# A change to a kernel

A Trainium2 kernel in raw Bass. Each change is traced through the code before it is run; then its result is given, and at the end why.

## The inputs

From the reference program:

~~~python
kernel_name = 'mk_seq_preln_d1_jaxref_r4_a4c478'
~~~

The reference program's inputs, by name, type and shape:

~~~text
L0_attn_x: float32 [1, 4096, 256]
L0_attn_q_w: float32 [256, 256]
L0_attn_q_b: float32 [256]
L0_attn_k_w: float32 [256, 256]
L0_attn_k_b: float32 [256]
L0_attn_v_w: float32 [256, 256]
L0_attn_v_b: float32 [256]
L0_attn_conv_w: float32 [256, 1, 3]
L0_attn_conv_b: float32 [256]
L0_attn_out_w: float32 [256, 256]
L0_attn_out_b: float32 [256]
L0_ffn_fast_b: float32 [16, 16]
L0_ffn_w_fc: float32 [1024, 256]
L0_ffn_w_proj: float32 [256, 1024]
L0_ffn_u: float32 [1024, 16]
L0_ffn_v: float32 [16, 256]
L0_ffn_gate: float32 []
~~~

## The kernel

This version passes the check below.

~~~python
import struct
from contextlib import ExitStack
import concourse.bass as bass
from concourse import mybir
F32 = mybir.dt.float32
BF16 = mybir.dt.bfloat16
ALU = mybir.AluOpType
ACT = mybir.ActivationFunctionType
AX_X = mybir.AxisListType.X
P = 128
BANK = 512
LN_EPS = 1e-5
SCALE_MIN = 1e-5
PARTS = 3
Q_PART = (0, 0, 0, 1, 1, 2)
K_PART = (0, 1, 2, 0, 1, 0)
MINUS_ONES = struct.unpack("<f", struct.pack("<I", 0xBF80BF80))[0]
def build_layer(nc, x, q_wT, q_b, k_wT, k_b, v_wT, v_b, conv_w, conv_b, o_wT, o_b,
                fast_bT, w_fc, w_proj, uT, v_lr, gate, ident_f, out):
    N, C = x.shape
    NK = N // 2
    D = 16
    H = C // D
    KC = C // P
    F = w_fc.shape[0]
    FT = F // P
    R = uT.shape[0]
    G = 4
    NG = H // G
    CH = BANK
    NCH = N // CH
    QT = CH // P
    NB = NCH * NG
    KT = NK // P
    SPLIT = len(Q_PART) * D
    ROWS = SPLIT + PARTS
    VW = D + 1
    SC = 1024
    NSC = N // SC
    SK = SC // 2
    ST = SC // P
    LEAD = 4
    SLOTS = 4
    RING = 2 * G
    SCALE = float(D) ** -0.5
    with ExitStack() as ctx:
        queue = {name: [] for name in ("tensor", "vector", "scalar", "gpsimd", "sync")}
        def counter(name):
            return {"sem": ctx.enter_context(nc.semaphore(name)), "count": 0}
        def do(engine, issue, sig=None, by=1):
            queue[engine].append((issue, sig, by))
            if sig is None:
                return None
            sig["count"] += by
            return sig["sem"], sig["count"]
        def wait(engine, *marks):
            for mark in marks:
                if mark is not None:
                    queue[engine].append((lambda e, m=mark: e.wait_ge(m[0], m[1]), None, 0))
        def issue_all(name, e):
            for issue, sig, by in queue[name]:
                ins = issue(e)
                if sig is not None:
                    ins.then_inc(sig["sem"], by)
        def sb(name, shape, dt=F32):
            return ctx.enter_context(nc.sbuf_tensor(name, shape, dt))
        keys = sb("keys", [ROWS, H, NK], BF16)
        queries = sb("queries", [ROWS, SLOTS, G, CH], BF16)
        xnT = sb("xnT", [P, KC, 1 + N])
        values = sb("values", [P, KT, H, VW])
        ring = sb("ring", [P, RING * CH])
        probs = [ring[:, i * CH:(i + 1) * CH] for i in range(RING)]
        qw = sb("qw", [P, KC, C])
        ow = sb("ow", [P, KC, C])
        w1 = sb("w1", [P, KC, F])
        kw, vw = w1[:, 0, 0:KC * C].rearrange("p (k c) -> p k c", k=KC), \
            w1[:, 1, 0:KC * C].rearrange("p (k c) -> p k c", k=KC)
        w2_all = sb("w2_all", [P, FT * C])
        w2 = w2_all[:, :].bitcast(BF16)[:, 0:FT * C].rearrange("p (f c) -> p f c", f=FT)
        w2_scale = sb("w2_scale", [P, C])
        full = sb("full", [P, CH])
        rest = sb("rest", [P, CH])
        part = sb("part", [P, PARTS, CH], BF16)
        r2 = sb("r2", [P, FT * C])
        xds = [r2[:, i * KC * SK:(i + 1) * KC * SK].rearrange("p (k n) -> p k n", k=KC) for i in range(2)]
        oT = sb("oT", [P, CH])
        attn_all = sb("attn_all", [P, 2 * QT * C])
        attn = attn_all[:, 0:QT * C].rearrange("p (t c) -> p t c", t=QT)
        attnT = attn_all[:, QT * C:2 * QT * C].rearrange("p (k n) -> p k n", k=KC)
        x1 = sb("x1", [P, QT, C])
        xs = [b.rearrange("p (t c) -> p t c", t=ST) for b in
              (ring[:, 0:ST * C], ring[:, ST * C:2 * ST * C], w2_all[:, :], attn_all[:, :])]
        relu = sb("relu", [P, BANK])
        mrows = sb("mrows", [P, CH], BF16)
        ow_parts = ow[:, :, :].bitcast(BF16)
        split_sets = ((full[:, :], rest[:, :], [part[:, j, :] for j in range(PARTS)]),
                      (oT[:, :], relu[:, :], [mrows[:, :], ow_parts[:, 0, :], ow_parts[:, 1, :]]))
        maxes = sb("maxes", [P, 2, QT, G, 2])
        slice_maxes = sb("slice_maxes", [P, QT, G, NSC])
        maxs = sb("maxs", [P, QT, G])
        maxr = sb("maxr", [P, QT, G])
        mparts = sb("mparts", [P, QT, P], BF16)
        rden = sb("rden", [P, QT, G])
        stats = sb("stats", [P, NSC * ST, 6])
        meanvar = sb("meanvar", [P, NSC * ST, 2])
        rstd = sb("rstd", [P, NSC * ST])
        shift = sb("shift", [P, NSC * ST])
        half = sb("half", [P, NSC * ST])
        ident = sb("ident", [P, P])
        identb = sb("identb", [P, P], BF16)
        vb_all = sb("vb_all", [P, C])
        ob_all = sb("ob_all", [P, C])
        qb = sb("qb", [P, KC])
        qbs = sb("qbs", [P, KC])
        kb = sb("kb", [P, KC])
        cw = sb("cw", [P, KC, 3])
        cb = sb("cb", [P, KC])
        fbT = sb("fbT", [R, R])
        vlr = sb("vlr", [R, C])
        uTs = x1[0:R, :, :].rearrange("r t c -> r (t c)")
        gcol = sb("gcol", [R, 1])
        low = sb("low", [R, C])
        wstat = sb("wstat", [P, 4])
        psum = [ctx.enter_context(nc.psum_tensor(f"bank{i}", [P, BANK], F32)) for i in range(4, 8)]
        wide = [ctx.enter_context(nc.psum_tensor(f"wide{i}", [P, 2 * BANK], F32)) for i in range(2)]
        score_banks = [0, 1]
        pv_bank, misc_bank = psum[2], psum[3]
        k_parts = nc.dram_tensor("k_parts", [PARTS, C, NK], BF16).ap()
        q_parts = nc.dram_tensor("q_parts", [2, PARTS, P, CH], BF16).ap()
        s_const = counter("s_const")
        s_const2 = counter("s_const2")
        s_x = [counter(f"s_x{i}") for i in range(NSC)]
        s_kout = [counter(f"s_kout{i}") for i in range(2 * NSC)]
        s_kin = [counter(f"s_kin{i}") for i in range(NSC)]
        s_qout = [counter(f"s_qout{i}") for i in range(2)]
        s_qin = [counter(f"s_qin{i}") for i in range(2)]
        s_minus = counter("s_minus")
        s_ow = counter("s_ow")
        s_mrows = counter("s_mrows")
        s_xload = counter("s_xload")
        s_store = counter("s_store")
        s_w = [counter(f"s_w{i}") for i in range(2)]
        s_pool = counter("s_pool")
        s_dve = counter("s_dve")
        s_act = counter("s_act")
        s_pe = counter("s_pe")
        s_max_scores = counter("s_max_scores")
        s_max = counter("s_max")
        s_scores = counter("s_scores")
        s_exp = counter("s_exp")
        s_pv = counter("s_pv")
        def pe(issue, sig=s_pe):
            return do("tensor", issue, sig)
        def matmul(o, lhsT, rhs, start=True, stop=True, sig=None):
            return do("tensor", lambda e: e.matmul(o, lhsT, rhs, start=start, stop=stop), sig)
        def transpose(o, i, eye, sig=None):
            return do("tensor", lambda e: e.transpose(o, i, eye), sig)
        def dve(issue, sig=s_dve):
            return do("vector", issue, sig)
        def act(o, i, func, bias=0.0, scale=1.0, sig=s_act):
            if func is None:
                return do("scalar", lambda e: e.copy(o, i), sig)
            return do("scalar", lambda e: e.activation(o, i, func, bias=bias, scale=scale), sig)
        def pool(issue, sig=s_pool):
            return do("gpsimd", issue, sig)
        def dma(o, i, sig):
            return do("sync", lambda e: e.dma_start(o, i), sig, by=16)
        banks = [p[:, :] for p in psum] + [w[:, j * BANK:(j + 1) * BANK] for w in wide for j in range(2)]
        free = {}
        lent = {"banks": [0, 1, 3], "next": 0}
        def borrow():
            i = lent["banks"][lent["next"] % len(lent["banks"])]
            lent["next"] += 1
            wait("tensor", free.get(i))
            return i, banks[i]
        def give_back(i, reader):
            free[i] = reader
        def load_slice(s):
            return dma(xs[s], x[s * SC:(s + 1) * SC, :].rearrange("(t p) c -> p t c", p=P), s_x[s])
        def contraction(matrix):
            return matrix.rearrange("(k p) c -> p k c", p=P)
        x_loaded = {0: load_slice(0)}
        for dst, src in ((ident[:, :], ident_f), (cw[:, :, :], contraction(conv_w)), (cb[:, :], conv_b),
                         (kw, contraction(k_wT)), (kb[:, :], k_b),
                         (vw, contraction(v_wT)), (vb_all[:, :], v_b.rearrange("(a c) -> a c", a=1).broadcast_to([P, C])),
                         (qw[:, :, :], contraction(q_wT)), (qb[:, :], q_b)):
            consts = dma(dst, src, s_const)
        for s in range(1, NSC):
            x_loaded[s] = load_slice(s)
        for dst, src in ((ob_all[:, :], o_b.rearrange("(a c) -> a c", a=1).broadcast_to([P, C])),
                         (fbT[:, :], fast_bT), (vlr[:, :], v_lr), (uTs, uT),
                         (gcol[:, :], gate.rearrange("(a c) -> a c", a=1).broadcast_to([R, 1]))):
            late_consts = dma(dst, src, s_const2)
        pool(lambda e: e.memset(half[:, :], -0.5))
        pool(lambda e: e.memset(xnT[:, :, 0:1], 0.0))
        pool(lambda e: e.memset(mparts[:, :, :], 0.0))
        pool_consts = pool(lambda e: e.memset(values[:, :, :, D:VW], 1.0))
        wait("gpsimd", pool_consts)
        m = pool(lambda e: e.memset(keys[SPLIT:ROWS, 0, :].bitcast(F32), MINUS_ONES))
        wait("gpsimd", m)
        wait("sync", m)
        minus_ones = dma(keys[SPLIT:ROWS, 1:H, :], keys[SPLIT:ROWS, 0:1, :].broadcast_to([PARTS, H - 1, NK]),
                         s_minus)
        pv_read = dve(lambda e: e.memset(pv_bank[:, :], 0.0))
        aggregated = [None]
        def layer_norm_stats(tiles, t0, ready, stats_read):
            at = slice(t0, t0 + len(tiles))
            wait("vector", ready, aggregated[0])
            for t, tokens in enumerate(tiles):
                mark = dve(lambda e, t=t, tokens=tokens: e.bn_stats(stats[:, t0 + t, :], tokens))
            wait("vector", mark, *stats_read)
            for t in range(t0, t0 + len(tiles)):
                mark = dve(lambda e, t=t: e.bn_aggr(meanvar[:, t, :], stats[:, t, :]))
            aggregated[0] = mark
            wait("gpsimd", mark, pool_consts, *stats_read)
            mark = pool(lambda e: e.tensor_scalar(rstd[:, at], meanvar[:, at, 1], LN_EPS, None, ALU.add))
            wait("gpsimd", mark)
            mark = pool(lambda e: e.tensor_tensor(rstd[:, at], rstd[:, at], half[:, at], ALU.pow))
            wait("gpsimd", mark)
            mark = pool(lambda e: e.tensor_tensor(shift[:, at], meanvar[:, at, 0], rstd[:, at], ALU.mult))
            wait("gpsimd", mark)
            return pool(lambda e: e.tensor_scalar(shift[:, at], shift[:, at], -1.0, None, ALU.mult))
        def normalise(engine, sig, dst, src, t):
            return do(engine, lambda e: e.tensor_scalar(dst, src, rstd[:, t:t + 1], shift[:, t:t + 1],
                                                        ALU.mult, ALU.add), sig)
        split_read = [{"full": None, "parts": None} for _ in split_sets]
        def split(which, bank, ready, bias, scale, engine, sig, store, store_sig, copier=None):
            copier, copier_sig = copier or (engine, sig)
            def rounding(dst, src):
                if copier == "scalar":
                    return lambda e: e.copy(dst, src)
                if copier == "gpsimd":
                    return lambda e: e.tensor_scalar(dst, src, 1.0, 1.0, ALU.mult, ALU.mult)
                return lambda e: e.tensor_copy(dst, src)
            i, b = bank
            whole_t, rest_t, parts = split_sets[which]
            read = split_read[which]
            wait("scalar", ready, read["full"])
            whole = act(whole_t, b, ACT.Identity, bias=bias, scale=scale)
            give_back(i, whole)
            wait(copier, whole, read["parts"])
            first = do(copier, rounding(parts[0], whole_t), copier_sig)
            wait(engine, first)
            m = do(engine, lambda e: e.tensor_tensor(rest_t, whole_t, parts[0], ALU.subtract), sig)
            wait(copier, m)
            second = do(copier, rounding(parts[1], rest_t), copier_sig)
            wait(engine, second)
            third = do(engine, lambda e: e.tensor_tensor(parts[2], rest_t, parts[1], ALU.subtract), sig)
            for j, mark in enumerate((first, second, third)):
                wait("sync", mark)
                stored = dma(store(j), parts[j], store_sig)
            read["full"], read["parts"] = third, stored
            return stored
        norm_ready = {}
        normalised = []
        xs_read = [None] * NSC
        xd_read, xd_ready = [None, None], [None, None]
        xnT_ready, k_ready = [], []
        def stats_of_slice(s):
            norm_ready[s] = layer_norm_stats([xs[s][:, t, :] for t in range(ST)], s * ST, x_loaded[s], ())
        def normalise_slice(s):
            wait("scalar", norm_ready[s])
            wait("gpsimd", norm_ready[s])
            for t in range(ST):
                tokens, col = xs[s][:, t, :], s * ST + t
                if t % 2:
                    mark = act(tokens, tokens, ACT.Identity, bias=shift[:, col:col + 1], scale=rstd[:, col:col + 1])
                else:
                    mark = normalise("gpsimd", s_pool, tokens, tokens, col)
                normalised.append(mark)
        def turn_slice(s):
            for half_slice in range(ST // QT):
                tiles = range(half_slice * QT, (half_slice + 1) * QT)
                wait("tensor", consts, *[normalised[s * ST + t] for t in tiles])
                for k in range(KC):
                    i, bank = borrow()
                    for j, t in enumerate(tiles):
                        m = transpose(bank[:, j * P:(j + 1) * P], xs[s][:, t, k * P:(k + 1) * P], ident[:, :], s_pe)
                    wait("scalar", m)
                    at = 1 + s * SC + half_slice * BANK
                    got = act(xnT[:, k, at:at + BANK], bank, None)
                    give_back(i, got)
            xs_read[s] = m
            xnT_ready.append(got)
        v_ready = None
        def convolve(s):
            xd = xds[s % 2]
            wait("vector", xnT_ready[s], xd_read[s % 2], consts, pool_consts)
            for k in range(KC):
                tap = [xnT[:, k, s * SC + i:s * SC + i + 2 * SK - 1:2] for i in range(3)]
                m = dve(lambda e, k=k, a=tap[1]: e.tensor_scalar(xd[:, k, :], a, cw[:, k, 1:2], cb[:, k:k + 1],
                                                                 ALU.mult, ALU.add))
                for i in (0, 2):
                    wait("vector", m)
                    m = dve(lambda e, k=k, i=i, a=tap[i]: e.scalar_tensor_tensor(
                        out=xd[:, k, :], in0=a, scalar=cw[:, k, i:i + 1], in1=xd[:, k, :],
                        op0=ALU.mult, op1=ALU.add))
            xd_ready[s % 2] = m
        def keys_of_slice(s):
            xd = xds[s % 2]
            wait("tensor", xd_ready[s % 2])
            for c in range(KC):
                bank = borrow()
                for k in range(KC):
                    m = matmul(bank[1], kw[:, k, c * P:(c + 1) * P], xd[:, k, :], start=(k == 0),
                               stop=(k == KC - 1), sig=s_pe)
                on_vector = c == 0 and s < 2
                engine, sig = ("vector", s_dve) if on_vector else ("gpsimd", s_pool)
                stored = split(c, bank, m, kb[:, c:c + 1], 1.0, engine, sig,
                               lambda j, c=c: k_parts[j, c * P:(c + 1) * P, s * SK:(s + 1) * SK], s_kout[2 * s + c],
                               copier=None if on_vector else ("scalar", s_act))
                wait("sync", stored)
                hs = c * (H // KC)
                for i, j in enumerate(K_PART):
                    m = dma(keys[i * D:(i + 1) * D, hs:hs + H // KC, s * SK:(s + 1) * SK],
                            k_parts[j, c * P:(c + 1) * P, s * SK:(s + 1) * SK].rearrange("(h d) n -> d h n", d=D),
                            s_kin[s])
            k_ready.append(m)
        def values_of_slice(s, beside=0):
            nonlocal v_ready
            xd = xds[s % 2]
            for pair in range(SK // P // 2):
                i, bank = borrow()
                for j in range(2):
                    if j:
                        early_maxima(beside)
                    o, kt = bank[:, j * C:(j + 1) * C], pair * 2 + j
                    for k in range(KC):
                        m = matmul(o, xd[:, k, kt * P:(kt + 1) * P], vw[:, k, :], start=(k == 0),
                                   stop=(k == KC - 1), sig=s_pe)
                xd_read[s % 2] = m
                kt = s * (SK // P) + pair * 2
                v = values[:, kt:kt + 2, :, 0:D]
                wait("scalar", m)
                m = act(v, bank.rearrange("p (t h d) -> p t h d", t=2, h=H), None)
                give_back(i, m)
                wait("gpsimd", m, consts)
                v_ready = pool(lambda e, v=v: e.tensor_tensor(
                    v, v, vb_all[:, :].rearrange("p (h d) -> p h d", d=D).unsqueeze(1).broadcast_to([P, 2, H, D]),
                    ALU.add))
                early_maxima(beside)
        q_ready = {}
        q_stored = {}
        scores_mark = {}
        q_rows_ready = {}
        unit = {"n": 0, "max": []}
        tile = {"n": 0, "exp": []}
        quad_done = []
        oT_read = attn_read = relu_read = mrows_read = None
        def queries_of(pair, engine="gpsimd", sig=s_pool, copier=None):
            c, hc, par, slot = pair // KC, pair % KC, pair % 2, (2 * pair) % SLOTS
            bank = borrow()
            wait("tensor", xnT_ready[c * CH // SC])
            for k in range(KC):
                m = matmul(bank[1], qw[:, k, hc * P:(hc + 1) * P], xnT[:, k, 1 + c * CH:1 + (c + 1) * CH],
                           start=(k == 0), stop=(k == KC - 1), sig=s_pe)
            wait("sync", q_ready.get(pair - 2))
            wait("scalar", qbs_ready)
            stored = split(0, bank, m, qbs[:, hc:hc + 1], SCALE, engine, sig,
                           lambda j: q_parts[par, j, :, :], s_qout[par], copier)
            wait("sync", stored, scores_mark.get(2 * pair - SLOTS + 1))
            for i, j in enumerate(Q_PART):
                m = dma(queries[i * D:(i + 1) * D, slot:slot + 2, :, :].rearrange("d b g n -> d (b g) n"),
                        q_parts[par, j, :, :].rearrange("(h d) n -> d h n", d=D), s_qin[par])
            q_ready[pair] = m
        def max_scores(b, q, g, at, j):
            n = unit["n"]
            bank = wide[n % 2]
            if b == 0:
                g, key_at, ready, over = g + j, at * SK, k_ready[at], slice_maxes[:, q, g:g + 2, at]
            else:
                key_at, ready, over = at * (NK // 2) + j * BANK, None, maxes[:, b % 2, q, g, at:at + 1]
            if j == 0:
                wait("tensor", q_ready[b // 2], ready)
                if n >= 2:
                    wait("tensor", unit["max"][n - 2])
            m = matmul(bank[:, j * BANK:(j + 1) * BANK], queries[0:SPLIT, b % SLOTS, g, q * P:(q + 1) * P],
                       keys[0:SPLIT, b % NG * G + g, key_at:key_at + BANK], sig=s_max_scores if j else None)
            if j == 1:
                unit["n"] += 1
                wait("vector", m, maxes_read[b % 2])
                read = bank[:, :].rearrange("p (j n) -> p j n", j=2) if b == 0 else bank[:, :]
                unit["max"].append(dve(lambda e: e.tensor_reduce(over, read, AX_X, ALU.max), s_max))
        oT_ready = attn_ready = None
        def max_units(b):
            if b == 0:
                return [(b, q, g, s, j) for s in range(NSC) for q in range(QT) for g in range(0, G, 2) for j in range(2)]
            return [(b, q, g, h, j) for q in range(QT) for g in range(G) for h in range(2) for j in range(2)]
        mparts_read = None
        maxes_read = [None, None]
        maxs_read = None
        def split_max(b):
            nonlocal maxs_read
            cols = mparts[:, :, :].rearrange("p t (g w) -> p t g w", g=G)
            mx = maxes[:, b % 2, :, :, :]
            wait("vector", unit["max"][-1], maxs_read)
            if b == 0:
                m = dve(lambda e: e.tensor_reduce(maxs[:, :, :], slice_maxes[:, :, :, :], AX_X, ALU.max))
            else:
                maxes_read[b % 2] = m = dve(lambda e: e.tensor_tensor(maxs[:, :, :], mx[:, :, :, 0], mx[:, :, :, 1],
                                                                      ALU.max))
            wait("gpsimd", mparts_read)
            left = maxs
            for j in range(PARTS):
                wait("gpsimd", m)
                m = pool(lambda e, j=j, a=left: e.tensor_scalar(cols[:, :, :, j], a[:, :, :], 1.0, 1.0,
                                                                ALU.mult, ALU.mult))
                if j < PARTS - 1:
                    wait("gpsimd", m)
                    m = pool(lambda e, j=j, a=left: e.tensor_tensor(maxr[:, :, :], a[:, :, :], cols[:, :, :, j],
                                                                    ALU.subtract))
                    left = maxr
            maxs_read = m
            return m
        def place_max(b, ready):
            nonlocal mparts_read
            i, bank = borrow()
            turned = bank[:, 0:BANK // 2].bitcast(BF16)
            wait("tensor", ready, identb_ready)
            for q in range(QT):
                m = transpose(turned[:, q * P:(q + 1) * P], mparts[:, q, :], identb[:, :], s_pe)
            mparts_read = m
            wait("scalar", m, q_rows_ready.get(b - 1, mrows_read))
            m = act(mrows[:, :], turned, None)
            give_back(i, m)
            wait("sync", m, scores_mark.get(b - SLOTS))
            for g in range(G):
                m = dma(queries[SPLIT:ROWS, b % SLOTS, g, :], mrows[32 * g:32 * g + PARTS, :], s_mrows)
            q_rows_ready[b] = m
        def score_tile(b, kt, g):
            n, head = tile["n"], b % NG * G + g
            tile["n"] += 1
            in_use = score_banks if b < NB - 1 else score_banks + [4, 5, 6, 7]
            i = in_use[n % len(in_use)]
            bank = banks[i]
            if kt == 0 and g == 0:
                wait("tensor", q_rows_ready[b], minus_ones)
            wait("tensor", free.get(i))
            m = matmul(bank, keys[0:ROWS, head, kt * P:(kt + 1) * P], queries[0:ROWS, b % SLOTS, g, :],
                       sig=s_scores)
            scores_mark[b] = m
            wait("scalar", m)
            if n < RING:
                wait("scalar", xs_read[n * CH // (ST * C)])
            else:
                wait("scalar", quad_done[n // G - 2])
            tile["exp"].append(act(probs[n % RING], bank, ACT.Exp, sig=s_exp))
            free[i] = tile["exp"][-1]
        def times_v(step):
            nonlocal pv_read
            b, kt = step // KT, step % KT
            wait("tensor", tile["exp"][G * step + G - 1], v_ready)
            if kt == 0:
                wait("tensor", pv_read)
            for g in range(G):
                m = matmul(pv_bank[32 * g:32 * g + VW, :], values[:, kt, b % NG * G + g, :],
                           probs[(G * step + g) % RING], start=(kt == 0), stop=(kt == KT - 1),
                           sig=s_pv if g == G - 1 else None)
            quad_done.append(m)
        def copy_sums():
            nonlocal pv_read, oT_ready
            wait("scalar", quad_done[-1], oT_read)
            oT_ready = pv_read = act(oT[:, :], pv_bank[:, :], None)
        def divide_sums(b):
            nonlocal oT_read, attn_ready
            i, bank = borrow()
            wait("tensor", oT_ready)
            for q in range(QT):
                m = transpose(bank[:, q * P:(q + 1) * P], oT[:, q * P:(q + 1) * P], ident[:, :], s_pe)
            oT_read = m
            sums = bank.rearrange("p (t g w) -> p t g w", t=QT, g=G)
            wait("vector", m, attn_read)
            m = dve(lambda e: e.reciprocal(rden[:, :, :], sums[:, :, :, D]))
            wait("vector", m)
            at = b % NG * G * D
            attn_ready = dve(lambda e: e.tensor_tensor(
                attn[:, :, at:at + G * D].rearrange("p t (g d) -> p t g d", g=G), sums[:, :, :, 0:D],
                rden[:, :, :].unsqueeze(3).broadcast_to([P, QT, G, D]), ALU.mult))
            give_back(i, attn_ready)
        w_ready = {}
        def ternary(w, t1, t2, ready, scaled=True):
            wait("gpsimd", ready)
            steps = [lambda e: e.tensor_scalar(t1, w, wstat[:, 1:2], None, ALU.is_gt),
                     lambda e: e.tensor_scalar(t2, w, wstat[:, 2:3], None, ALU.is_lt),
                     lambda e: e.tensor_tensor(t1, t1, t2, ALU.subtract),
                     lambda e: e.tensor_tensor(t1, t1, w, ALU.subtract),
                     lambda e: e.tensor_tensor(w, w, t1, ALU.add)]
            if scaled:
                steps.append(lambda e: e.tensor_scalar(w, w, wstat[:, 0:1], None, ALU.mult))
            for issue in steps:
                m = pool(issue)
                wait("gpsimd", m)
            return m
        def scales(w, width, ready):
            wait("vector", ready, wstat_read[0])
            m = dve(lambda e: e.tensor_reduce(wstat[:, 3:4], w, AX_X, ALU.add, apply_absolute_value=True))
            wait("vector", m)
            m = dve(lambda e: e.tensor_scalar(wstat[:, 0:1], wstat[:, 3:4], 1.0 / width, SCALE_MIN,
                                              ALU.mult, ALU.max))
            wait("vector", m)
            dve(lambda e: e.tensor_scalar(wstat[:, 1:2], wstat[:, 0:1], 0.5, None, ALU.mult))
            return dve(lambda e: e.tensor_scalar(wstat[:, 2:3], wstat[:, 0:1], -0.5, None, ALU.mult))
        wstat_read = [None]
        def ffn_weights():
            i, bank = borrow()
            wait("tensor", late_consts)
            m = matmul(bank[0:R, 0:C], fbT[:, :], vlr[:, :], sig=s_pe)
            wait("vector", m, late_consts)
            low_ready = dve(lambda e: e.tensor_scalar(low[:, :], bank[0:R, 0:C], gcol[:, 0:1], None, ALU.mult))
            give_back(i, low_ready)
            yield
            tmp = [None, None]
            def hidden_rows(f):
                base = f % 2 * 3 * C
                w, t1, t2 = (r2[:, base + i * C:base + (i + 1) * C] for i in range(3))
                wait("sync", xd_read[0], xd_read[1], tmp[f % 2])
                m = dma(w, w_fc[f * P:(f + 1) * P, :], s_w[f % 2])
                wstat_read[0] = ternary(w, t1, t2, scales(w, C, m))
                return w, wstat_read[0]
            following = hidden_rows(0)
            yield
            for f in range(FT):
                (w, m), following = following, hidden_rows(f + 1) if f + 1 < FT else None
                i, bank = borrow()
                wait("tensor", m, low_ready)
                for k in range(KC):
                    o = bank[:, k * P:(k + 1) * P]
                    matmul(o, w[:, k * P:(k + 1) * P], ident[:, :], start=True, stop=False)
                    m = matmul(o, low[:, k * P:(k + 1) * P], uTs[:, f * P:(f + 1) * P], start=False, stop=True,
                               sig=s_pe)
                tmp[f % 2] = m
                wait("scalar", m, xd_read[1])
                w_ready[1] = act(w1[:, :, f * P:(f + 1) * P],
                                 bank[:, 0:C].rearrange("p (k n) -> p k n", k=KC), None)
                give_back(i, w_ready[1])
                yield
            wide_w = r2[:, 0:F]
            for c in range(KC):
                wait("sync", tmp[0], tmp[1])
                ready = dma(wide_w, w_proj[c * P:(c + 1) * P, :], s_w[c % 2])
                ready = scales(wide_w, F, ready)
                for h in range(2):
                    w = wide_w[:, h * BANK:(h + 1) * BANK]
                    m = ternary(w, r2[:, F:F + BANK], r2[:, F + BANK:F + 2 * BANK], ready,
                                scaled=False)
                    yield
                    if h == 0:
                        i, bank = borrow()
                        wait("tensor", ready)
                        m2 = matmul(bank[:, 0:P], wstat[:, 0:1].broadcast_to([P, P]), ident[:, :], sig=s_pe)
                        wait("scalar", m2)
                        w_ready[3] = act(w2_scale[:, c * P:(c + 1) * P], bank[:, 0:P], None)
                        give_back(i, w_ready[3])
                    yield
                    yield
                    i, bank = borrow()
                    wait("tensor", m)
                    for j in range(4):
                        m2 = transpose(bank[:, j * P:(j + 1) * P], w[:, j * P:(j + 1) * P], ident[:, :], s_pe)
                    wait("scalar", m2)
                    w_ready[2] = act(w2[:, 4 * h:4 * h + 4, c * P:(c + 1) * P],
                                     bank.rearrange("p (j n) -> p j n", j=4), None)
                    give_back(i, w_ready[2])
                wstat_read[0] = m
                tmp = [m2, m2]
                yield
            r2_read[0] = m2
        r2_read = [None]
        state = {"stored": None, "attnT": None, "relu": None}
        def chunk_tail(c):
            nonlocal attn_read, stats_read, relu_read
            last = c == NCH - 1
            HT = QT // 2
            HN = HT * P
            elementwise, ew_sig = ("vector", s_dve) if last else ("gpsimd", s_pool)
            x2 = (ring if last else r2)[:, 0:QT * C].rearrange("p (t c) -> p t c", t=QT)
            halves = [b[:, :].bitcast(BF16).rearrange("p (j n) -> p j n", n=FT * HN) for b in (r2, w2_all, ring)]
            hidden = [[halves[0][:, 0, :], halves[0][:, 1, :], halves[1][:, 1, :]]] * 2
            if last:
                hidden[1] = [halves[2][:, 1 + j, :] for j in range(PARTS)]
            rows = out[c * CH:(c + 1) * CH, :].rearrange("(t p) c -> p t c", p=P)
            wait("sync", state["stored"] if c else w_ready[1])
            m = dma(x1[:, :, :], x[c * CH:(c + 1) * CH, :].rearrange("(t p) c -> p t c", p=P), s_xload)
            wait("gpsimd", m, late_consts)
            x1_ready = pool(lambda e: e.tensor_tensor(
                x1[:, :, :], x1[:, :, :], ob_all[:, :].unsqueeze(1).broadcast_to([P, QT, C]), ALU.add))
            def turn(src, ready, h):
                i, bank = borrow()
                wait("tensor", ready)
                for k in range(KC):
                    for q in range(HT):
                        at = k * HN + q * P
                        m = transpose(bank[:, at:at + P], src[:, h * HT + q, k * P:(k + 1) * P], ident[:, :], s_pe)
                wait("scalar", m, state["attnT"])
                got = act(attnT[:, :, h * HN:(h + 1) * HN], bank.rearrange("p (k n) -> p k n", k=KC), None)
                give_back(i, got)
                return m, got
            turned = [None, None]
            normed = [None, None]
            for h in range(2):
                attn_read, turned[h] = turn(attn, attn_ready, h)
                yield
            for h in range(2):
                i, bank = borrow()
                wait("tensor", turned[h], ow_ready)
                for j in range(HT):
                    q = HT * h + j
                    for k in range(KC):
                        m = matmul(bank[:, j * C:(j + 1) * C], attnT[:, k, q * P:(q + 1) * P], ow[:, k, :],
                                   start=(k == 0), stop=(k == KC - 1), sig=s_pe)
                state["attnT"] = m
                tiles = x1[:, HT * h:HT * (h + 1), :]
                wait("vector", m, x1_ready)
                m = dve(lambda e, tiles=tiles, bank=bank: e.tensor_tensor(
                    tiles, bank.rearrange("p (t c) -> p t c", t=HT), tiles, ALU.add))
                give_back(i, m)
                ready = layer_norm_stats([x1[:, q, :] for q in range(HT * h, HT * (h + 1))], HT * h, m, stats_read)
                wait(elementwise, ready, r2_read[0], quad_done[-1] if last else None)
                for q in range(HT * h, HT * (h + 1)):
                    normed[h] = normalise(elementwise, ew_sig, x2[:, q, :], x1[:, q, :], q)
                stats_read = (normed[h],)
                yield
            yield
            for h in range(2):
                _, turned[h] = turn(x2, normed[h], h)
                yield
            hidden_ready = [[], []]
            lanes = [(relu, elementwise, ew_sig, elementwise)]
            if last:
                lanes = [(relu, "vector", s_dve, "scalar"), (full, "vector", s_dve, "scalar"),
                         (oT, "gpsimd", s_pool, "gpsimd")]
            lane_read = [(relu_read,), (split_read[0]["full"],), (oT_read,)]
            def widen(units):
                marks = []
                for (h, fp), (buf, engine, sig, _), read in zip(units, lanes, lane_read):
                    i, bank = borrow()
                    wait("tensor", turned[h], w_ready[1])
                    for j in range(2):
                        f = 2 * fp + j
                        for k in range(KC):
                            m = matmul(bank[:, j * HN:(j + 1) * HN], w1[:, k, f * P:(f + 1) * P],
                                       attnT[:, k, h * HN:(h + 1) * HN], start=(k == 0), stop=(k == KC - 1),
                                       sig=s_pe)
                    state["attnT"] = m
                    wait("scalar", m, *read)
                    marks.append(act(buf[:, :], bank, ACT.Relu))
                    give_back(i, marks[-1])
                parts = [[p[:, fp * BANK:(fp + 1) * BANK] for p in hidden[h]] for h, fp in units]
                for u, (buf, engine, sig, _) in enumerate(lanes[:len(units)]):
                    wait(engine, marks[u])
                    marks[u] = do(engine, lambda e, b=buf: e.tensor_tensor(b[:, :], b[:, :], b[:, :], ALU.mult), sig)
                    wait(engine, r2_read[0])
                for j in range(PARTS - 1):
                    for u, (buf, engine, sig, copier) in enumerate(lanes[:len(units)]):
                        dst = parts[u][j]
                        wait(copier, marks[u])
                        if copier == "scalar":
                            marks[u] = act(dst, buf[:, :], None)
                        else:
                            marks[u] = do(copier, lambda e, d=dst, b=buf: e.tensor_scalar(
                                d, b[:, :], 1.0, 1.0, ALU.mult, ALU.mult), sig)
                    for u, (buf, engine, sig, _) in enumerate(lanes[:len(units)]):
                        left = buf[:, :] if j < PARTS - 2 else parts[u][PARTS - 1]
                        wait(engine, marks[u])
                        marks[u] = do(engine, lambda e, l=left, b=buf, d=parts[u][j]: e.tensor_tensor(
                            l, b[:, :], d, ALU.subtract), sig)
                for u, (h, _) in enumerate(units):
                    lane_read[u] = (marks[u],)
                    hidden_ready[h].append(marks[u])
            def narrow(h):
                i, bank = borrow()
                wait("tensor", *hidden_ready[h], w_ready[2])
                for j in range(HT):
                    for f in range(FT):
                        at = f * HN + j * P
                        for p, part_p in enumerate(hidden[h]):
                            m = matmul(bank[:, j * C:(j + 1) * C], part_p[:, at:at + P], w2[:, f, :],
                                       start=(f == 0 and p == 0), stop=(f == FT - 1 and p == PARTS - 1), sig=s_pe)
                r2_read[0] = m
                tiles = x1[:, HT * h:HT * (h + 1), :]
                wait("vector", m, w_ready[3])
                product = bank.rearrange("p (t c) -> p t c", t=HT)
                m = dve(lambda e: e.tensor_tensor(
                    product, product, w2_scale[:, :].unsqueeze(1).broadcast_to([P, HT, C]), ALU.mult))
                wait("vector", m)
                m = dve(lambda e, tiles=tiles, bank=bank: e.tensor_tensor(
                    tiles, bank.rearrange("p (t c) -> p t c", t=HT), tiles, ALU.add))
                give_back(i, m)
                wait("sync", m)
                state["stored"] = dma(rows[:, HT * h:HT * (h + 1), :], tiles, s_store)
            if last:
                units = [(h, fp) for h in range(2) for fp in range(FT // 2)]
                for u in range(0, len(units), len(lanes)):
                    widen(units[u:u + len(lanes)])
                narrow(0)
                narrow(1)
            else:
                for h in range(2):
                    for fp in range(FT // 2):
                        widen([(h, fp)])
                        yield
                    narrow(h)
                    yield
            relu_read = lane_read[0][0]
        units = [u for b in range(NB) for u in max_units(b)]
        per_step = len(max_units(0)) // KT
        stats_of_slice(0)
        wait("vector", consts)
        identb_ready = dve(lambda e: e.tensor_copy(identb[:, :], ident[:, :]))
        qbs_ready = dve(lambda e: e.tensor_scalar(qbs[:, :], qb[:, :], SCALE, None, ALU.mult))
        of_slice = per_step * KT // NSC
        early = 0
        def early_maxima(share):
            nonlocal early
            for u in units[early:early + share]:
                max_scores(*u)
            early += share
        normalise_slice(0)
        stats_of_slice(1)
        turn_slice(0)
        normalise_slice(1)
        stats_of_slice(2)
        convolve(0)
        turn_slice(1)
        normalise_slice(2)
        keys_of_slice(0)
        stats_of_slice(3)
        convolve(1)
        queries_of(0, "vector", s_dve, ("scalar", s_act))
        normalise_slice(3)
        values_of_slice(0)
        turn_slice(2)
        keys_of_slice(1)
        convolve(2)
        values_of_slice(1)
        turn_slice(3)
        convolve(3)
        keys_of_slice(2)
        early_maxima(of_slice // 2)
        keys_of_slice(3)
        early_maxima(of_slice // 2)
        for s in range(2, NSC):
            values_of_slice(s, of_slice * P // SK)
        stats_read = normalised[-2:]
        lent["banks"], lent["next"] = [3], 0
        wait("sync", split_read[1]["full"], split_read[1]["parts"])
        ow_ready = dma(ow[:, :, :], contraction(o_wT), s_ow)
        oT_read, relu_read, mrows_read = (split_read[1]["full"],) * 2 + (split_read[1]["parts"],)
        taken = per_step * KT
        early_maxima(taken - early)
        parts0 = split_max(0)
        early_maxima(per_step)
        place_max(0, parts0)
        early_maxima(2 * per_step)
        taken = early
        stage = ffn_weights()
        for step in range(NB * KT + 1):
            b, kt = step // KT, step % KT
            if step == (NB - 1) * KT:
                free.update({i: unit["max"][-1] for i in range(4, 8)})
            if b < NB:
                target = min(per_step * (step + 1 + KT + LEAD),
                             early + -(-(2 * per_step * KT - early) * (step + 1) // (KT - LEAD)))
                later = units[taken:target]
                taken = target
                score_tile(b, kt, 0)
                score_tile(b, kt, 1)
                for u in later[:3]:
                    max_scores(*u)
                score_tile(b, kt, 2)
                for u in later[3:]:
                    max_scores(*u)
                score_tile(b, kt, 3)
                if kt == KT - LEAD - 1 and b + 1 < NB:
                    parts = split_max(b + 1)
                if kt == KT - LEAD + 1 and b + 1 < NB:
                    place_max(b + 1, parts)
                if kt == 1 and b % 2 == 0 and b + 2 < NB:
                    queries_of(b // 2 + 1)
                if kt == 2 and b > 0:
                    divide_sums(b - 1)
                if kt in (3, 5, 7, 9, 11, 15):
                    if kt == 3 and b % NG == 0 and b > 0:
                        for _ in stage:
                            pass
                        stage = chunk_tail(b // NG - 1)
                    next(stage, None)
            if step > 0:
                times_v(step - 1)
                if step % KT == 0:
                    copy_sums()
        lent["banks"], lent["next"] = [3, 0, 1, 4, 5, 6, 7], 0
        divide_sums(NB - 1)
        for _ in chunk_tail(NCH - 1):
            pass
        for s in s_kout + s_qout + [s_store]:
            wait("sync", (s["sem"], s["count"]))
        with nc.Block() as block:
            @block.tensor
            def _(e):
                issue_all("tensor", e)
            @block.vector
            def _(e):
                issue_all("vector", e)
            @block.scalar
            def _(e):
                issue_all("scalar", e)
            @block.gpsimd
            def _(e):
                issue_all("gpsimd", e)
            @block.sync
            def _(e):
                issue_all("sync", e)
def kernel(**inputs):
    import numpy as np
    import concourse.bacc as bacc
    from concourse.bass_utils import run_bass_kernel_spmd
    def get(name):
        return np.asarray(inputs[name])
    def by_partition(name):
        return get(name).reshape(-1, P).T
    x = get("L0_attn_x")
    arrays = {
        "x": x.reshape(x.shape[1:]),
        "q_wT": get("L0_attn_q_w").T, "q_b": by_partition("L0_attn_q_b"),
        "k_wT": get("L0_attn_k_w").T, "k_b": by_partition("L0_attn_k_b"),
        "v_wT": get("L0_attn_v_w").T, "v_b": get("L0_attn_v_b"),
        "conv_w": get("L0_attn_conv_w").reshape(x.shape[2], -1), "conv_b": by_partition("L0_attn_conv_b"),
        "o_wT": get("L0_attn_out_w").T, "o_b": get("L0_attn_out_b"),
        "fast_bT": get("L0_ffn_fast_b").T,
        "w_fc": get("L0_ffn_w_fc"), "w_proj": get("L0_ffn_w_proj"),
        "uT": get("L0_ffn_u").T, "v_lr": get("L0_ffn_v"), "gate": get("L0_ffn_gate").reshape(1),
        "ident_f": np.eye(P, dtype=np.float32),
    }
    arrays = {name: np.ascontiguousarray(a) for name, a in arrays.items()}
    nc = bacc.Bacc("TRN2", target_bir_lowering=False, num_devices=1)
    args = [nc.dram_tensor(name, a.shape, mybir.dt.from_np(a.dtype), kind="ExternalInput").ap()
            for name, a in arrays.items()]
    out = nc.dram_tensor("out", arrays["x"].shape, F32, kind="ExternalOutput").ap()
    build_layer(nc, *args, out)
    result = run_bass_kernel_spmd(nc, [arrays], core_ids=[0])
    return result.results[0]["out"].reshape(x.shape)
~~~

## The check

Each version is built for the chip and then run in the instruction-level simulator with its race detector on. The run must end, and the outputs must be finite and agree with the reference within bounds. A version can fail by a data race, a semaphore race, a deadlock, NaN or inf, wrong values, a read of memory that it has not written, or a refusal by the build. The simulator fills memory that was never written with NaN and refuses most reads of bytes that still belong to an earlier tile. The race detector takes semaphore waits and drains, with what follows from them, as order. Queue order serves between TensorE's matmuls and transposes, except in the row-tile case below; on another engine it does not order a compute instruction's write after an earlier compute instruction's read, whatever the distance. It also counts as data races, when nothing orders them, two engines on one PSUM bank and 32-partition quadrant, reads included; two matmuls from different row tiles of one tiling mode into one bank and quadrant; and two Pool instructions in which different Q7 cores both read or both write the same 16 partitions, the cores being counted from each operand's start partition. A wait on an engine's compute instruction covers its earlier compute instructions. Most reads of SBUF or PSUM bytes last written under another tensor's name are refused, padding included.

## Change 1, to the kernel above

~~~diff
--- before.py
+++ after.py
@@ -509,18 +509,20 @@
             low_ready = dve(lambda e: e.tensor_scalar(low[:, :], bank[0:R, 0:C], gcol[:, 0:1], None, ALU.mult))
             give_back(i, low_ready)
             yield
-            tmp = [None, None]
+            AHEAD = 3
+            tmp = [None] * AHEAD
             def hidden_rows(f):
-                base = f % 2 * 3 * C
-                w, t1, t2 = (r2[:, base + i * C:base + (i + 1) * C] for i in range(3))
-                wait("sync", xd_read[0], xd_read[1], tmp[f % 2])
+                w, t1, t2 = (r2[:, i * C:(i + 1) * C] for i in (f % AHEAD, AHEAD, AHEAD + 1))
+                wait("sync", xd_read[0], xd_read[1], tmp[f % AHEAD])
                 m = dma(w, w_fc[f * P:(f + 1) * P, :], s_w[f % 2])
                 wstat_read[0] = ternary(w, t1, t2, scales(w, C, m))
                 return w, wstat_read[0]
-            following = hidden_rows(0)
+            following = [hidden_rows(f) for f in range(AHEAD - 1)]
             yield
             for f in range(FT):
-                (w, m), following = following, hidden_rows(f + 1) if f + 1 < FT else None
+                w, m = following.pop(0)
+                if f + AHEAD - 1 < FT:
+                    following.append(hidden_rows(f + AHEAD - 1))
                 i, bank = borrow()
                 wait("tensor", m, low_ready)
                 for k in range(KC):
@@ -528,7 +530,7 @@
                     matmul(o, w[:, k * P:(k + 1) * P], ident[:, :], start=True, stop=False)
                     m = matmul(o, low[:, k * P:(k + 1) * P], uTs[:, f * P:(f + 1) * P], start=False, stop=True,
                                sig=s_pe)
-                tmp[f % 2] = m
+                tmp[f % AHEAD] = m
                 wait("scalar", m, xd_read[1])
                 w_ready[1] = act(w1[:, :, f * P:(f + 1) * P],
                                  bank[:, 0:C].rearrange("p (k n) -> p k n", k=KC), None)
@@ -536,7 +538,7 @@
                 yield
             wide_w = r2[:, 0:F]
             for c in range(KC):
-                wait("sync", tmp[0], tmp[1])
+                wait("sync", *tmp)
                 ready = dma(wide_w, w_proj[c * P:(c + 1) * P, :], s_w[c % 2])
                 ready = scales(wide_w, F, ready)
                 for h in range(2):
@@ -562,7 +564,7 @@
                                      bank.rearrange("p (j n) -> p j n", j=4), None)
                     give_back(i, w_ready[2])
                 wstat_read[0] = m
-                tmp = [m2, m2]
+                tmp = [m2]
                 yield
             r2_read[0] = m2
         r2_read = [None]
~~~

### Trace

1. The diff, in order.
- `AHEAD = 3`, `tmp = [None] * AHEAD`: the list of last readers grows from 2 to 3 entries.
- `hidden_rows`: `w` lies in r2 slot `f % 3`; `t1`, `t2` are slots 3 and 4, shared by every f. The sync wait becomes `tmp[f % AHEAD]`. The DMA still signals `s_w[f % 2]`.
- `following` becomes a list, started with f = 0 and f = 1; each trip pops one entry and appends f + 2.
- `tmp[f % AHEAD] = m` after the matmuls of trip f.
- Before the w_proj load: `wait("sync", *tmp)`.
- After each c: `tmp = [m2]`.

2. Shapes. `xs` holds four slices, so NSC = 4, N = 4096, NK = 2048, KT = 16. `w2` is filled with `4 * h : 4 * h + 4` for h in 0, 1, and `wide_w[:, h * BANK:...]` covers F = 1024, so FT = 8. `attnT` and the bank views give C = 256, KC = 2. r2 has 2048 fp32 columns. Slots 0 to 4 cover columns 0 to 1279, inside r2. No buffer is added, so space is unchanged.

3. Does a weight slot get overwritten while still read? Slot 0 holds f = 0, 3, 6. The call `hidden_rows(3)` is made in trip 1 and waits `tmp[0]`, set in trip 0 to the last matmul of f = 0. That matmul waits on the ternary mark, and the ternary is the last Pool use of w. `hidden_rows(7)`, called in trip 5, waits `tmp[1]`, the matmul of f = 4. The slot's last vector read, in `scales`, precedes the ternary through its mark. Slots are closed by the line `wait("sync", xd_read[0], xd_read[1], tmp[f % AHEAD])`.

4. Do the shared t1 and t2 clash? Only Pool writes and reads them. The `ternary` loop does `m = pool(issue)` then `wait("gpsimd", m)` after every step, so the steps of f = 1 start after those of f = 0 are complete. The first use is over old xds bytes: the DMA waited on both xd_read marks, and Pool follows that DMA through `scales`. These bytes are written before being read, under the name r2. Closed.

5. Is wstat safe when two rows are prepared in one stage? `scales` for f = 1 does `wait("vector", ready, wstat_read[0])`, and wstat_read[0] is the ternary mark of f = 0. That mark covers the final scaling step that reads `wstat[:, 0:1]`. Within `scales`, the last two writes read column 0, which the preceding wait orders. The returned mark covers both. Closed.

6. Transition to w_proj. After trip 7, tmp holds the marks of f = 6, 7, 5. `wait("sync", *tmp)` covers all readers of slots 0 to 2, and matmul 7 follows the last ternary, so columns 768 to 1023 (slot 3) are free as well. The Pool scratch at F onward overlaps slot 4, used by Pool only, with its steps ended. For c = 1, `tmp = [m2]` is the last transpose, whose wait follows the second ternary; the same m2 twice was used before. Closed.

7. Does the generator still fit its schedule? The yields are unchanged in number: one after low, one after the first preparation, one for each f. Popping: the list starts as [0, 1], each trip pops one, and appends occur for f + 2 < 8, that is, trips 0 to 5. Trips 6 and 7 pop the two left. No trip pops an empty list, and no wait names a later instruction: `hidden_rows(f + 2)` waits on matmul f - 1, already queued. No deadlock arises from this.

8. The semaphore `s_w[f % 2]`. DMA 0 signals s_w[0] to 16, DMA 1 signals s_w[1] to 16, DMA 2 signals s_w[0] to 32, DMA 3 signals s_w[1] to 32. `scales(w, C, m)` makes vector wait s_w[0] >= 16 for DMA 0. Can DMA 2 be in flight before that wait passes? Its sync waits are xd_read[0], xd_read[1] and `tmp[2 % 3] = tmp[2]`, which is None at trip 0. The xd_read marks are the ones DMA 0 already waited on, so they add no order.

9. Does other sync work between the two calls give the order? The first `next(stage, None)` at kt 3 of b = 0 issues the low matmul, kt 5 issues hidden_rows(0) and (1), and kt 7 issues trip 0 with hidden_rows(2). `queries_of` runs at kt 1 and `place_max` at kt 13; `chunk_tail` has not begun. No sync entry lies between DMA 1 and DMA 2. Sync therefore issues DMA 0, 1, 2 back to back, with no dependence on vector's wait.

10. Consequence. The Trainium skill's DMA page says each of up to 16 engines posts its own +1, that completion is not FIFO for an issuing engine, and that two DMAs in flight on one semaphore can fill the count of the first. So vector's wait for s_w[0] >= 16 can be met by a mixture such as 15 increments of DMA 0 and one of DMA 2. In the old code, DMA 2 waited on matmul 0, which followed ternary 0, `scales` and thus that wait; this order has gone.

11. A middle trip. DMA 3 on s_w[1] waits matmul 0. Matmul 0 needs ternary 0, not vector's wait for DMA 1 (s_w[1] >= 16). The same holds for DMA f + 2 behind matmul f - 1: nothing orders it after vector's wait for DMA f. The last such pair is DMA 7 against DMA 5, behind matmul 4. The fault recurs through the loop.

12. Weighing. Slot reuse, scratch, wstat and the transition hold. The first fault met is the wait at s_w[0] >= 16 with DMA 2's increments unordered against it, present in the ordering graph on every schedule. A possible early read of slot 0 by `tensor_reduce` would be its consequence and might be reported as a data race instead, but the primary fault is the shared semaphore. A semaphore race is forecast.

Verdict before the run: it fails with a semaphore race (chance of passing: 4 in 100).

### Result

The version failed with a semaphore race.

~~~text
SemaphoreRace: DVE (I-14076) waits for semaphore $127 s_w0 >= 16, which can be met by SP (I-26246) (incremented it to 16) and also by SP (I-26252) (incremented it to 32): on hardware the wait may pass after either.
~~~

## Trying a fix

Steps 8 to 10 found this fault: DVE I-14076 is the first `tensor_reduce`'s wait in `scales`, $127 is `s_w0`, SP I-26246 is the load of f = 0 (to 16), and SP I-26252 that of f = 2 (to 32). Each slot needs its own semaphore.

~~~diff
--- before.py
+++ after.py
@@ -140,5 +140,5 @@
         s_xload = counter("s_xload")
         s_store = counter("s_store")
-        s_w = [counter(f"s_w{i}") for i in range(2)]
+        s_w = [counter(f"s_w{i}") for i in range(3)]
         s_pool = counter("s_pool")
         s_dve = counter("s_dve")
@@ -515,5 +515,5 @@
                 w, t1, t2 = (r2[:, i * C:(i + 1) * C] for i in (f % AHEAD, AHEAD, AHEAD + 1))
                 wait("sync", xd_read[0], xd_read[1], tmp[f % AHEAD])
-                m = dma(w, w_fc[f * P:(f + 1) * P, :], s_w[f % 2])
+                m = dma(w, w_fc[f * P:(f + 1) * P, :], s_w[f % AHEAD])
                 wstat_read[0] = ternary(w, t1, t2, scales(w, C, m))
                 return w, wstat_read[0]
~~~

Load f + 3 now follows load f on a semaphore. Its wait on `tmp[f % AHEAD]` names matmul f, which follows ternary f, `scales` and the counted wait. The w_proj loads use `s_w[0]` and `s_w[1]` after all marks in `tmp`, so they are ordered too. One more semaphore fits the 256. The remaining risk is a hidden race over r2 or `wstat`; the traced waits close both. Chance of passing: 94 in 100.

The patched version passed the check.

The run confirms that the race on `s_w0` is gone and no second fault shows; the patched version was not run on a chip. The patch cures the fault and adds no wait, so the three-row prefetch stays; it costs one semaphore. Loads 0, 1 and 2 are issued with no wait on one another, so without an added wait, and with vector waiting for each load by itself, they need three semaphores; a wait that put load 2 behind vector's wait for load 0 would also remove the race.

## Why change 1 failed

An increment that a `>=` wait does not count is harmless if it is ordered after the wait or after the increments counted; load 2's is ordered after neither. That, with the Trainium skill's DMA page on two DMAs sharing a semaphore, decides the case. Before the change, `tmp[f % 2]` put load 2 behind matmul 0, and so behind the wait. By that page a chip could be harmed too: `tensor_reduce` could read a row not fully landed (not run).

The trace in hindsight. The forecast was right, by the right cause: steps 8 to 10 decided it. Step 11 is false: "nothing orders it after vector's wait for DMA f" and "The fault recurs through the loop". The tensor queue also waits on `unit["max"][n - 2]`. Rows 0 and 1 are prepared at kt 5, after 102 unit entries. At kt 6 the entry for n = 53 makes tensor wait on maximum 51, queued on vector behind the wait for DMA 1. Matmul 0 comes at kt 7, so DMA 3 is ordered. At least two steps of about four entries separate later stages, ordering those pairs likewise. Among the row loads that share a semaphore in change 1, only DMA 0 with DMA 2 is open. The patched version's pass supports the slot, scratch and `wstat` findings of steps 3 to 5.

To carry over. When a prefetch is deepened, recompute which earlier instruction each DMA waits on and compare the number of semaphores with the new depth. For every pair sharing a semaphore, follow all queue waits, including those of interleaved unrelated work, before calling it ordered or open.
